# A change to a kernel

A Trainium2 kernel in raw Bass. Each change is traced through the code before it is run; then its result is given, and at the end why.

## The inputs

From the reference program:

~~~python
kernel_name = 'mk_seq_preln_d1_jaxref_r4_11a00e'
~~~

The reference program's inputs, by name, type and shape:

~~~text
L0_attn_x: float32 [2, 2048, 1024]
L0_attn_Wq_d: float32 [1024, 12]
L0_attn_bq_d: float32 [12]
L0_attn_W_qk: float32 [12, 128]
L0_attn_b_qk: float32 [128]
L0_attn_Wkv_d: float32 [1024, 4]
L0_attn_bkv_d: float32 [4]
L0_attn_Wv_u: float32 [4, 1024]
L0_attn_bv_u: float32 [1024]
L0_attn_Wo: float32 [1024, 1024]
L0_attn_bo: float32 [1024]
L0_ffn_lora_A: float32 [8, 16, 1024]
L0_ffn_lora_B: float32 [8, 1024, 16]
L0_ffn_W: float32 [1024, 1024]
L0_ffn_bias: float32 [1024]
L0_ffn_lora_weights: float32 [8]
~~~

## The kernel

This version passes the check below. Parts that the changes do not touch are left out, as marked.

~~~python
from contextlib import ExitStack
import concourse.bass as bass
from concourse import mybir
F32 = mybir.dt.float32
F32R = mybir.dt.float32r
BF16 = mybir.dt.bfloat16
I32 = mybir.dt.int32
ALU = mybir.AluOpType
ACT = mybir.ActivationFunctionType
AX = mybir.AxisListType
P = 128
N = 512
def build_block(nc, x, wq_d, bq_d, w_qk, b_qk, wkv_d, bkv_d, wv_u, bv_u, wo, bo,
                lora_a, lora_b, w_ffn, bias_ffn, lora_w, out):
    B, S, D = x.shape
    QL = wq_d.shape[1]
    L = wkv_d.shape[1]
    H = w_qk.shape[1] // L
    HD = wv_u.shape[1] // H
    NL, RANK = lora_a.shape[0], lora_a.shape[1]
    LORA_SCALE = 2.0
    EPS = 1e-5
    SCALE = L ** -0.5
    BOUND_LIMIT = 30.0
    T = B * S
    CHUNKS = T // N
    CB = S // N
    TT = N // P
    KT = S // P
    KB = D // P
    G4 = H // 4
    W5 = L + 1
    PARTS = 3
    ROWS = PARTS * W5
    QROW = 96
# ... lines 36 to 38 left out
    qd = nc.dram_tensor("q_parts", [H, ROWS, T], BF16, kind="Internal").ap()
    with ExitStack() as ctx:
        def sb(name, shape, dt):
            return ctx.enter_context(nc.sbuf_tensor(name, shape, dt))
        def sem(name):
            return ctx.enter_context(nc.semaphore(name))
        ps = ctx.enter_context(nc.psum_tensor("ps", [P, 8, N], F32))
        ident = sb("ident", [P, P], F32)
# ... lines 47 to 56 left out
        lora_bt = sb("lora_bt", [P, D], F32)
# ... lines 58 to 66 left out
        AREA = 2 * KB * D
        area_at = nc.sbuf_base
        area = sb("area", [P, AREA], F32)
        w_eff = nc.alloc_sbuf_tensor_at("w_eff", [P, 2, KB, D], F32R, offset=area_at)
# ... lines 71 to 75 left out
        CW = 3 * W5
# ... lines 77 to 79 left out
        probs = sb("probs", [P, 2, 4 * N], F32)
        q_parts = nc.alloc_sbuf_tensor_at("q_parts_sb", [P, 2, PARTS, N], BF16, offset=probs_at)
        lat = nc.alloc_sbuf_tensor_at("lat", [P, 2, N], F32, offset=probs_at + 4 * PARTS * N)
        down_part = nc.alloc_sbuf_tensor_at("down_part", [P, N], F32, offset=probs_at + 4 * (PARTS + 2) * N)
        part_b = nc.alloc_sbuf_tensor_at("part_b", [P, 2, N], BF16, offset=probs_at + 4 * (PARTS + 3) * N)
        part_f = sb("part_f", [P, 2, N], F32)
# ... lines 86 to 99 left out
        shift_min = sb("shift_min", [P, B + 1], F32)
        tight_f = sb("tight_f", [1, 1], F32)
        tight = sb("tight", [1, 1], I32)
# ... lines 103 to 105 left out
        w_stage = [y, xn]
# ... lines 107 to 126 left out
        v_set, v_ln, v_lat, v_shift, v_rec, v_hi = (sem(n) for n in ("v_set", "v_ln", "v_lat", "v_shift", "v_rec", "v_hi"))
        prep_ps = sem("prep_ps")
        prep_ok = sem("prep_ok")
# ... lines 130 to 134 left out
        down_done = sem("down_done")
        part_ready = sem("part_ready")
        spread_ps = sem("spread_ps")
# ... lines 138 to 144 left out
        p_own = sem("p_own")
        q_split = sem("q_split")
        q_stored = [sem("q_stored0"), sem("q_stored1")]
# ... lines 148 to 151 left out
        shift_split = sem("shift_split")
# ... lines 153 to 155 left out
        tight_ps = sem("tight_ps")
        tight_ok = sem("tight_ok")
# ... lines 158 to 163 left out
        m_split = sem("m_split")
        m_read = sem("m_read")
        m_stored = sem("m_stored")
        q_loaded = [sem("q_loaded0"), sem("q_loaded1")]
        s_ready = sem("s_ready")
        exp_done = sem("exp_done")
        pv_done = sem("pv_done")
# ... lines 171 to 184 left out
        W_IN = 6 * 16
        LORA_IN = (6 + KB) * 16
        PAIRS = 2 * KT
        UNITS = 2 * TT
        START = 2
        START_AT_2 = (t_moved, lat_ready, caug_ready, q_read, lat_split, caug_ps, q_ps, part_ready, spread_ps,
                      t_ready, ffn_moved, y_ready, proj_ready, o_back, ffn_ready)
        Q_STORES = 16 * PARTS
        SHIFTS = 16 * PARTS * CHUNKS
        SCORE_SLOTS = 3
        SUMS, SHARED = 6, 7
        TILE_STEPS = 2 + 3 * KB
        TURN_AT = 18 + 2 * TILE_STEPS
        TILE_AT = [18, 18 + TILE_STEPS, TURN_AT + 2, TURN_AT + 2 + TILE_STEPS]
        STORE_AT = [min(-(-(at + TILE_STEPS) // KT), G4 - 1) for at in TILE_AT]
        LOAD_AT = [min(g + 1, G4 - 1) for g in STORE_AT]
        PREP_LORA, PREP_VO, PREP_PART, PREP_BIAS, PREP_W = 2, 4, 6, 8, 10
        PREP_ALL = PREP_W + 2 * KB
        @block.sync
        def _(sp):
            for s in START_AT_2:
# ... lines 206 to 208 left out
            def first_tiles(half):
                for t in range(TT):
                    sp.dma_start(x_tiles[half][:, t, :], x_t[half * TT + t]).then_inc(x_in[half][t], 16)
# ... lines 212 to 225 left out
            def load_tiles(c, half):
                for t in range(TT):
                    sp.wait_ge(xn_ready, c * TT + t + 1)
                    sp.dma_start(x_tiles[half][:, t, :], x_t[(c + 2) * TT + t]).then_inc(x_in[half][t], 16)
            def store_q(c, slot):
                sp.wait_ge(q_split, c + 1)
                for k in range(PARTS):
                    sp.dma_start(qd[:, k * W5:k * W5 + L, bass.ds(c * N, N)], q_parts[:, slot, k, :]).then_inc(q_stored[slot], 16)
            for half in range(2):
                load_tiles(half, half)
# ... lines 236 to 239 left out
            def store_shifts(b):
                sp.wait_ge(shift_split, b + 1)
                for j in range(CB):
                    for k in range(PARTS):
                        sp.dma_start(qd[:, k * W5 + L, (b * CB + j) * N:(b * CB + j + 1) * N],
                                     shift_parts[32 * j:32 * j + H, k, :]).then_inc(shift_stored, 16)
            def load_q(c, g, slot, done):
                src = qd[bass.ds(g * 4, 4), :, bass.ds(c * N, N)].rearrange("h r n -> r h n")
                for j in range(PARTS):
                    sp.dma_start(q_in[32 * j:32 * j + ROWS, slot], src).then_inc(done, 16)
            for c in (CHUNKS - 4, CHUNKS - 3):
                store_q(c, c % 2)
            store_shifts(0)
            for c in (CHUNKS - 2, CHUNKS - 1):
                store_q(c, c % 2)
            for slot in range(2):
                sp.wait_ge(q_stored[slot], Q_STORES * (1 + CHUNKS // 2))
            sp.wait_ge(shift_stored, SHIFTS // 2)
            sp.wait_ge(q_zero, 1)
            load_q(0, 0, 0, q_loaded[0])
            store_shifts(1)
            sp.wait_ge(shift_stored, SHIFTS)
            sp.wait_ge(tight_ok, 1)
            with sp.If(sp.value_load(tight[:, :], min_val=0, max_val=1) < 1):
                with sp.Fori(0, CHUNKS) as c:
# ... lines 265 to 269 left out
                    for k in range(PARTS):
                        sp.dma_start(qd[:, k * W5 + L, bass.ds(c * N, N)], shift_parts[0:H, k, :]).then_inc(m_stored, 16)
                    sp.wait_ge(m_stored, PARTS * 16)
                    sp.sem_inc(m_stored, -PARTS * 16)
                sp.wait_ge(q_loaded[0], PARTS * 16)
                sp.sem_inc(q_loaded[0], -PARTS * 16)
                load_q(0, 0, 0, q_loaded[0])
            sp.wait_ge(t_ready, START + CHUNKS * KB)
            sp.dma_start(wv_in, wv_u).then_inc(lora_in, 16)
            for a in range(KB):
# ... lines 280 to 284 left out
            def load_w():
                for half in range(2):
                    sp.wait_ge(prep_ps, PREP_PART + half)
                    sp.dma_start(w_stage[half][:, :, :], w_ffn[half * 4 * P:(half + 1) * 4 * P, :]
                                 .rearrange("(a p) n -> p a n", p=P)).then_inc(stage_in[half], 16)
            def load_x(c, t, first):
                if first:
                    sp.wait_ge(prep_ps, PREP_W + KB - 1)
                else:
                    sp.wait_ge(out_done[t], c * 16)
                sp.dma_start(y[:, t, :], x_t[c * TT + t]).then_inc(x_back[t], 16)
            def store_out(p, t):
                sp.wait_ge(ffn_moved, START + (p * TT + t + 1) * 2)
                sp.dma_start(out_t[p * TT + t], y[:, t, :]).then_inc(out_done[t], 16)
            def beside_attention(c, first, last):
                for g in range(G4):
                    if not (first and g == 0):
                        sp.wait_ge(s_ready, PAIRS * (c * G4 + g))
                    if g < G4 - 1:
                        load_q(c, g + 1, (g + 1) % 2, q_loaded[(g + 1) % 2])
# ... lines 305 to 324 left out
        def _(pool):
            pool.memset(ident[:, :], 0.0).then_inc(pool_zero, 1)
            pool.wait_ge(pool_zero, 1)
            pool.affine_select(out=ident[:, :], in_=ident[:, :], compare_op=ALU.not_equal, fill=1.0, base=0,
                               pattern=[[-1, P]], channel_multiplier=1).then_inc(const_ok, 1)
            pool.memset(ones[:, :], 1.0).then_inc(const_ok, 1)
            pool.memset(w_down[:, :, :], 0.0).then_inc(const_ok, 1)
            pool.memset(spread[:, :], 0.0).then_inc(const_ok, 1)
            pool.memset(key_t[:, :], 0.0).then_inc(const_ok, 1)
            pool.memset(c_wide[:, :, :], 0.0).then_inc(const_ok, 1)
            pool.memset(q_in[:, :, :, :], 0.0).then_inc(q_zero, 1)
            with pool.Fori(0, CHUNKS // 2) as i:
                for slot in range(2):
                    cols = bass.ds((i * 2 + slot) * N, N)
                    rest, parts = part_f[:, 1, :], q_parts[:, slot]
                    pool.wait_ge(q_here[slot], 2)
                    pool.tensor_tensor(rest, q_f32[:, cols], parts[:, 0, :], ALU.subtract).then_inc(p_own, 1)
                    pool.wait_ge(p_own, 1)
                    pool.tensor_copy(parts[:, 1, :], rest).then_inc(p_own, 1)
                    pool.wait_ge(p_own, 2)
                    pool.tensor_tensor(parts[:, 2, :], rest, parts[:, 1, :], ALU.subtract).then_inc(p_own, 1)
                    pool.wait_ge(p_own, 3)
                    pool.sem_inc(q_here[slot], -2)
                    pool.sem_inc(p_own, -3)
                    pool.sem_inc(q_split, 1)
            pool.wait_ge(prep_ok, PREP_W)
            with pool.Fori(0, CHUNKS) as c:
                for t in range(TT):
                    pool.wait_ge(x_back[t], (c + 1) * 16)
                    pool.tensor_tensor(y[:, t, :], y[:, t, :], attn_bias[:, :], ALU.add).then_inc(xb_ready, 1)
                for t in range(TT):
                    pool.wait_ge(xn_ready, (CHUNKS + c) * TT + t + 1)
                    pool.tensor_tensor(y[:, t, :], y[:, t, :], ffn_bias[:, :], ALU.add).then_inc(yb_ready, 1)
        @block.scalar
        def _(act):
            act.sem_inc(down_done, KB)
            def normalise(c, slot, t):
                if t == 0:
                    act.wait_ge(norm_ready, c + 1)
                nc.scalar.activation(xn_tiles[slot][:, t, :], x_tiles[slot][:, t, :], ACT.Identity,
                                     bias=nw[:, slot, 2, t:t + 1], scale=nw[:, slot, 3, t:t + 1]).then_inc(xn_ready, 1)
            def move_turned(c, kb):
                act.wait_ge(t_ready, START + c * KB + kb + 1)
                act.wait_ge(down_done, c * KB + kb + 1)
                nc.scalar.activation(x_turned[:, kb, :], ps[:, kb % 4, :], ACT.Copy).then_inc(t_moved, 1)
            def move_latents(c, slot):
                act.wait_ge(lat_split, START + c - 1)
                act.wait_ge(spread_ps, START + c + 1)
                nc.scalar.activation(lat[:, slot, :], ps[:, 5, :], ACT.Identity, bias=down_bias[:, 0:1]
                                     ).then_inc(lat_ready, 1)
            def move_products(c, slot, rounds):
                act.wait_ge(caug_ps, START + c + 1)
                nc.scalar.activation(c_wide[:, bass.ds(c * TT, TT), CW:CW + W5],
                                     ps[:, 6, :].rearrange("p (t m) -> p t m", t=TT)[:, :, 0:W5], ACT.Copy
                                     ).then_inc(caug_ready, 1)
                act.wait_ge(q_stored[slot], Q_STORES * (rounds + 1))
                act.wait_ge(q_ps, START + c + 1)
                nc.scalar.activation(q_parts[:, slot, 0, :], ps[:, 7, :], ACT.Identity, bias=bqk_sb[:, 1:2], scale=SCALE
                                     ).then_inc(q_here[slot], 1)
                nc.scalar.activation(q_f32[:, bass.ds(c * N, N)], ps[:, 7, :], ACT.Identity, bias=bqk_sb[:, 1:2], scale=SCALE
                                     ).then_inc(q_here[slot], 1)
                nc.scalar.activation(q_abs[:, bass.ds(c, 1), :].rearrange("p a n -> p (a n)"), ps[:, 7, :], ACT.Abs,
                                     bias=bqk_sb[:, 1:2], scale=SCALE).then_inc(q_read, 1)
            def move_chunk(c, slot, rounds, first=False, last=False):
                for kb in range(KB):
                    move_turned(c, kb)
                    if kb == 1 and not first:
                        move_latents(c - 1, 1 - slot)
                    if kb == 4 and not first:
                        move_products(c - 1, 1 - slot, rounds)
                    if kb in (2, 3, 5, 6) and not last:
                        if kb == 2 and not first:
                            act.wait_ge(t_ready, START + c * KB)
                        normalise(c + 1, 1 - slot, (2, 3, 5, 6).index(kb))
                act.wait_ge(spread_ps, START + c)
                act.wait_ge(down_done, (c + 2) * KB)
                nc.scalar.activation(down_part[:, :], ps[:, 4, :], ACT.Copy).then_inc(part_ready, 1)
            for t in range(TT):
                normalise(0, 0, t)
            act.wait_ge(down_ok, 3)
            move_chunk(0, 0, 0, first=True)
            with act.Fori(0, CHUNKS // 2 - 1) as i:
                for half in range(2):
                    move_chunk(i * 2 + half + 1, 1 - half, i)
            move_chunk(CHUNKS - 1, 1, CHUNKS // 2 - 1, last=True)
            move_latents(CHUNKS - 1, 1)
            move_products(CHUNKS - 1, 1, CHUNKS // 2 - 1)
            act.wait_ge(tight_ok, 1)
            with act.If(act.value_load(tight[:, :], min_val=0, max_val=1) < 1):
                with act.Fori(0, CHUNKS) as c:
                    nc.scalar.activation(lat[:, 0, :], q_f32[:, bass.ds(c * N, N)], ACT.Abs).then_inc(m_abs, 1)
                    act.wait_ge(m_used, 1)
                    act.sem_inc(m_used, -1)
            def exps(c, first):
                for g in range(G4):
                    for kt in range(KT):
                        for pair in range(2):
                            i = 2 * kt + pair
                            act.wait_ge(s_ready, (c * G4 + g) * PAIRS + i + 1)
                            if pair == 0 and not (first and g == 0 and kt < 2):
                                act.wait_ge(pv_done, (c * G4 + g) * KT + kt - 1)
                            nc.scalar.activation(probs[:, kt % 2, bass.ts(pair, 2 * N)],
                                                 ps[:, 2 * (i % SCORE_SLOTS):2 * (i % SCORE_SLOTS) + 2, :]
                                                 .rearrange("p a n -> p (a n)"),
                                                 ACT.Exp).then_inc(exp_done, 1)
# ... lines 430 to 433 left out
        def _(pe):
            pe.wait_ge(w_in, W_IN)
            pe.wait_ge(const_ok, 6)
            pe.wait_ge(down_ok, 1)
            nc.tensor.matmul(ps[:, 7, 0:1], bias_row, ones[0:1, 0:1], start=True, stop=True).then_inc(bias_ps, 1)
            pe.wait_ge(down_ok, 3)
            def turn_x(c, slot, kb):
                if kb >= 4:
                    pe.wait_ge(t_moved, START + c * KB + kb - 3)
                for t in range(TT):
                    last = nc.tensor.transpose(ps[:, kb % 4, bass.ts(t, P)], xn_tiles[slot][:, t, bass.ts(kb, P)], ident[:, :])
                last.then_inc(t_ready, 1)
            def down(c, k):
                pe.wait_ge(t_moved, START + c * KB + k + 1)
                if k == 0:
                    pe.wait_ge(part_ready, START + c)
                i = k % 4
                nc.tensor.matmul(ps[32 * i:32 * i + 32, 4, :], w_down[:, k, :], x_turned[:, k, :], start=(k < 4), stop=(k >= 4)
                                 ).then_inc(down_done, 1)
            def sum_parts(c):
                if isinstance(c, int) and c == CHUNKS - 3:
                    pe.wait_ge(bound_w_ready, 1)
                if isinstance(c, int) and c == CHUNKS - 2:
                    pe.wait_ge(shift_split, 1)
                pe.wait_ge(part_ready, START + c + 1)
                pe.wait_ge(lat_ready, START + c)
                nc.tensor.matmul(ps[:, 5, :], spread[:, :], down_part[:, :], start=True, stop=True).then_inc(spread_ps, 1)
            def use_latents(c, slot):
                pe.wait_ge(lat_ready, START + c + 1)
                pe.wait_ge(caug_ready, START + c)
                for t in range(TT):
                    last = nc.tensor.transpose(ps[:, 6, bass.ts(t, P)], lat[:, slot, bass.ts(t, P)], ident[:, :])
                last.then_inc(caug_ps, 1)
                pe.wait_ge(q_read, START + c)
                nc.tensor.matmul(ps[:, 7, :], wqk_sb[QROW:QROW + QL, :], lat[QROW:QROW + QL, slot, :], start=True, stop=True
                                 ).then_inc(q_ps, 1)
            def largest(b):
                pe.wait_ge(c_max_ready, b + 1)
                nc.tensor.matmul(ps[:, 5, 0:1], sel_latent[:, :], c_maxb[:, b:b + 1], start=True, stop=True
                                 ).then_inc(bound_w_ps, 1)
            def bounds(b):
                pe.wait_ge(bound_w_ready, b + 1)
                for j in range(CB):
                    last = nc.tensor.matmul(ps[32 * j:32 * j + H, 5, :], bound_w[:, b, :], q_abs[:, b * CB + j, :],
                                            start=True, stop=True)
                last.then_inc(bound_ps, 1)
            def stage1(c, slot, first):
                pe.wait_ge(xn_ready, (c + 1) * TT)
                for kb in range(KB + 2):
                    if kb < KB:
                        turn_x(c, slot, kb)
                    if kb == 1 and not first:
                        sum_parts(c - 1)
                    if kb == 4 and not first:
                        use_latents(c - 1, 1 - slot)
                    if kb == 5 and isinstance(c, int) and c == CHUNKS - 3:
                        largest(0)
# ... lines 491 to 505 left out
            pe.wait_ge(min_ready, 1)
            nc.tensor.matmul(ps[0:1, 7, 0:P], shift_min[:, B:B + 1], ident[:, :], start=True, stop=True).then_inc(tight_ps, 1)
            pe.wait_ge(tight_ok, 1)
            with pe.If(pe.value_load(tight[:, :], min_val=0, max_val=1) < 1):
                for b in range(B):
                    with pe.Fori(b * CB, (b + 1) * CB) as c:
                        with pe.Fori(0, G4):
                            pe.wait_ge(m_loaded, PARTS * 16)
                            pe.sem_inc(m_loaded, -PARTS * 16)
                            for u in range(4 * TT):
# ... lines 516 to 526 left out
                        pe.sem_inc(m_abs, -1)
                        nc.tensor.matmul(ps[0:H, 6, :], bound_w[:, b, :], lat[:, 0, :], start=True, stop=False).then_inc(m_used, 1)
                        for t in range(TT):
                            last = nc.tensor.matmul(ps[0:H, 6, bass.ts(t, P)], row_max[:, t, :], ident[:, :],
                                                    start=False, stop=(t == TT - 1))
                        last.then_inc(m_sum_ps, 1)
                        pe.wait_ge(m_split, c + 1)
            def free_bank(m):
                pe.wait_ge(prep_ok, m)
            def turn_values():
                pe.wait_ge(lora_in, LORA_IN)
                for g in range(G4):
                    nc.tensor.transpose(ps[:, SHARED, bass.ts(g, L)], wv_in[:, bass.ts(g, P)], ident[0:L, 0:L])
                nc.tensor.transpose(ps[:, SHARED, G4 * L:G4 * L + G4], bv_rows, ident[0:G4, 0:G4]).then_inc(prep_ps, 1)
            def turn_lora(m):
                free_bank(m)
                for a in range(4):
                    last = nc.tensor.transpose(ps[:, SHARED, bass.ts(a, P)],
                                               lora_b_sb[:, (m - PREP_LORA) * 4 + a].rearrange("p n r -> p (n r)"), ident[:, :])
                last.then_inc(prep_ps, 1)
            def times_wo(m, weights, odd):
                half = m % 2
                if odd == 0:
                    free_bank(m)
                    pe.wait_ge(stage_in[half], 16)
                for g in range(odd, G4, 2):
                    i = g // 2
                    last = nc.tensor.matmul(ps[32 * i:32 * i + 32, SHARED, :], weights[:, g, :],
                                            w_stage[half][:, g // 2, bass.ts(g % 2, N)], start=(odd == 0), stop=(odd == 1))
                if odd == 1:
                    last.then_inc(prep_ps, 1)
            def sum_bias(m):
                free_bank(m)
                nc.tensor.matmul(ps[:, SHARED, :], ones[:, :], part_f[:, m % 2, :], start=True, stop=True
                                 ).then_inc(prep_ps, 1)
            def turn_w(k):
                m, kb, half = PREP_W + k, k % KB, k // KB
                free_bank(m)
                pe.wait_ge(stage_in[half], 32)
                if k == 4:
                    pe.wait_ge(o_normed, 1)
                for a in range(4):
                    nc.tensor.matmul(ps[:, SHARED, bass.ts(a, P)], w_stage[half][:, a, bass.ts(kb, P)], ident[:, :],
                                     start=(a == 0), stop=False)
            def add_lora(k):
                nc.tensor.matmul(ps[:, SHARED, :], lora_a_sb[:, bass.ts(k % KB, P)],
                                 lora_bt[:, bass.ts(k // KB, N)], start=False, stop=True).then_inc(prep_ps, 1)
            def prepare(g, kt):
                if g == 0 and kt == 3:
                    turn_values()
                if g == 0 and kt in (6, 9):
                    turn_lora(PREP_LORA + kt // 9)
                if g == 1 and kt % 2 == 0:
                    times_wo(PREP_VO + kt // 4, lv if kt < 8 else bv_wide, kt // 2 % 2)
                if g == 2 and kt in (4, 8):
                    sum_bias(PREP_BIAS + kt // 8)
                k, step = divmod((g - 3) * KT + kt, 5)
                if g >= 3 and step == 0:
                    turn_w(k)
                if g >= 3 and step == 2:
                    add_lora(k)
            def scores(c, b, g, kt, pair, first):
                i, at = 2 * kt + pair, 2 * ((2 * kt + pair) % SCORE_SLOTS)
                if i >= SCORE_SLOTS:
                    pe.wait_ge(exp_done, (c * G4 + g) * PAIRS + i - SCORE_SLOTS + 1)
                elif i < 2 and not (first and g == 0):
                    pe.wait_ge(exp_done, (c * G4 + g) * PAIRS - 1 + i)
                for h in (0, 1):
                    last = nc.tensor.matmul(ps[:, at + h, :], key_t[:, bass.ts(b * KT + kt, P)], q_in[:, g % 2, 2 * pair + h, :],
                                            start=True, stop=True)
                last.then_inc(s_ready, 1)
            def values(c, b, g, kt):
                at = CW - W5 * (g % 4)
                pe.wait_ge(exp_done, (c * G4 + g) * PAIRS + 2 * kt + 2)
                for h in range(4):
                    last = nc.tensor.matmul(ps[32 * h:32 * h + 32, SUMS, :], c_wide[:, b * KT + kt, at:at + 32],
                                            probs[:, kt % 2, bass.ts(h, N)], start=(kt == 0 and g % 4 == 0),
                                            stop=(kt == KT - 1 and g % 4 == 3))
                last.then_inc(pv_done, 1)
            def turn_o(c, half):
                pe.wait_ge(o_moved, 2 * c + half + 1)
                for t in range(TT):
                    last = nc.tensor.transpose(ps[:, SHARED, bass.ts(t, P)], o_sb[:, bass.ts(t, P)], ident[:, :])
                last.then_inc(o_turned, 1)
            THREE = ((0, 0), (0, 1), (1, 0))
            def turn_back(p):
                pe.wait_ge(o_normed, (p + 1) * 2)
                for t in range(TT):
                    last = nc.tensor.transpose(ps[:, SHARED, bass.ts(t, P)], o_q[:, t, :], ident[:, :])
                last.then_inc(o_back, 1)
            def project(p, t, n, bank):
                for i, (a, b) in enumerate(THREE):
                    last = nc.tensor.matmul(ps[:, bank, :], o_t[:, a, bass.ts(t, P)], w_vo[:, b, bass.ts(n, N)],
                                            start=(i == 0), stop=(i == 2))
                last.then_inc(proj_ready, 1)
            def turn_xn(p, t, u, bank):
                pe.wait_ge(xn_ready, (CHUNKS + p) * TT + t + 1)
                for a in range(4):
                    last = nc.tensor.transpose(ps[:, bank, bass.ts(a, P)], xn[:, t, bass.ts(4 * u + a, P)], ident[:, :])
                last.then_inc(t_ready, 1)
            def dense(p, t, half, kb, bank):
                for i, (a, b) in enumerate(THREE):
                    last = nc.tensor.matmul(ps[:, bank, :], xn_t[:, t % 2, a, kb, :], w_eff[:, b, kb, bass.ts(half, N)],
                                            start=(kb + i == 0), stop=(kb == KB - 1 and i == 2))
                if kb == KB - 1:
                    last.then_inc(ffn_ready, 1)
            def dense_beside(c, g, kt):
                p = c - 1
                if g == 0 and kt == 4:
                    turn_back(p)
                if g == 0 and 6 <= kt < 6 + 2 * TT:
                    t, n = divmod(kt - 6, 2)
                    if kt == 6:
                        pe.wait_ge(o_t_ready, p + 1)
                    else:
                        pe.wait_ge(y_ready, START + (p * TT + t) * 2 + n)
                    project(p, t, n, SHARED)
                for t in range(TT):
                    step = g * KT + kt - TILE_AT[t]
                    if step == 0:
                        if t == 2:
                            pe.wait_ge(o_normed, 2 * c + 1)
                        elif t:
                            pe.wait_ge(ffn_moved, START + (p * TT + t) * 2)
                        turn_xn(p, t, 0, SHARED)
                    elif step == 1:
                        pe.wait_ge(t_moved, START + CHUNKS * KB + (p * TT + t) * 2 + 1)
                        turn_xn(p, t, 1, SHARED)
                    elif 3 <= step < TILE_STEPS and step % 3 < 2:
                        half, kb = divmod((step - 3) // 3 * 2 + step % 3, KB)
                        if kb == 0 and half == 0:
                            pe.wait_ge(t_moved, START + CHUNKS * KB + (p * TT + t + 1) * 2)
                        elif kb == 0:
                            pe.wait_ge(ffn_moved, START + (p * TT + t) * 2 + 1)
                        dense(p, t, half, kb, SHARED)
            def attention(c, b, first):
                for g in range(G4):
                    pe.wait_ge(q_loaded[g % 2], (c * (G4 // 2) + g // 2 + 1) * 16 * PARTS)
                    for kt in range(KT):
                        for pair in range(2):
                            scores(c, b, g, kt, pair, first)
                        if kt == 0 and g:
                            values(c, b, g - 1, KT - 1)
                        elif kt:
                            if kt == 1 and g % 4 == 0 and not (first and g == 0):
                                pe.wait_ge(o_moved, 2 * c + g // 4)
                            values(c, b, g, kt - 1)
                        if kt == 2 and g == 0 and not first:
                            pe.wait_ge(ffn_moved, START + (c - 1) * TT * 2)
                            turn_o(c - 1, 1)
                        if first and kt == 3 and g == 4:
                            pe.wait_ge(prep_ok, PREP_W + 4)
                            turn_o(c, 0)
                        if not first and g * KT + kt == TURN_AT:
                            pe.wait_ge(ffn_moved, START + ((c - 1) * TT + 2) * 2)
                            turn_o(c, 0)
                        if first:
                            prepare(g, kt)
                        else:
                            dense_beside(c, g, kt)
                values(c, b, G4 - 1, KT - 1)
            attention(0, 0, True)
            pe.wait_ge(prep_ok, PREP_ALL)
            with pe.Fori(1, CB) as c:
                attention(c, 0, False)
            with pe.Fori(CB, CHUNKS) as c:
                attention(c, 1, False)
            p = CHUNKS - 1
            turn_o(p, 1)
            turn_back(p)
            pe.wait_ge(exp_done, CHUNKS * G4 * PAIRS)
            pe.wait_ge(o_t_ready, p + 1)
            def project_last(t):
                if t >= 2:
                    pe.wait_ge(y_ready, START + (p * TT + t - 1) * 2)
                for n in range(2):
                    project(p, t, n, 2 * (t % 2) + n)
            def turn_last(t):
                for u in range(2):
                    if t:
                        pe.wait_ge(t_moved, START + CHUNKS * KB + (p * TT + t - 1) * 2 + u + 1)
                    turn_xn(p, t, u, 4 + u)
# ... lines 709 to 724 left out
        def _(dve):
            class Chain:
                def __init__(self, s):
                    self.sem, self.n = s, 0
                def put(self, ins):
                    self.n += 1
                    ins.then_inc(self.sem, 1)
                def wait(self):
                    dve.wait_ge(self.sem, self.n)
                def then(self, ins):
                    self.put(ins)
                    self.wait()
                def end(self):
                    self.wait()
                    dve.sem_inc(self.sem, -self.n)
            def measure(ch, tile, t):
                for n in range(2):
                    ch.put(nc.vector.bn_stats(stats[:, t, n, :], tile[:, t, bass.ts(n, N)]))
# ... lines 743 to 757 left out
            def normalise(tiles=range(TT)):
                for t in tiles:
                    nc.vector.tensor_scalar(xn[:, t, :], y[:, t, :], mv[:, t, 0:1], nw[:, 0, 3, t:t + 1],
                                            ALU.subtract, ALU.mult).then_inc(xn_ready, 1)
            def split_shift(rows, bank, done, smallest=None, then=None):
                ch = Chain(v_shift)
                shift, shift_r = shift_f[0:rows, 0, :], shift_f[0:rows, 1, :]
                parts = shift_parts[0:rows]
                ch.then(nc.vector.tensor_scalar(shift, ps[0:rows, bank, :], -1.0, None, ALU.mult))
                if smallest is not None:
                    ch.then(nc.vector.tensor_reduce(smallest, shift, AX.X, ALU.min))
                if then:
                    then()
                ch.then(nc.vector.tensor_copy(parts[:, 0, :], shift))
                ch.then(nc.vector.tensor_tensor(shift_r, shift, parts[:, 0, :], ALU.subtract))
                ch.then(nc.vector.tensor_copy(parts[:, 1, :], shift_r))
                ch.end()
                nc.vector.tensor_tensor(parts[:, 2, :], shift_r, parts[:, 1, :], ALU.subtract).then_inc(done, 1)
            def split_three_pass(high, low, bank_part, moved):
                ch = Chain(v_hi)
                ch.then(nc.vector.tensor_copy(high, bank_part))
                ch.end()
                nc.vector.tensor_tensor(low, bank_part, high.bitcast(F32), ALU.subtract).then_inc(moved, 1)
            def statistics(rounds, half):
                ch = Chain(v_ln)
                for t in range(TT):
                    dve.wait_ge(x_in[half][t], rounds * 16)
                    measure(ch, x_tiles[half], t)
                deviations(ch, half)
                nc.vector.scalar_tensor_tensor(out=nw[:, half, 2, :], in0=mv[:, :, 0], scalar=-1.0, in1=nw[:, half, 3, :],
                                               op0=ALU.mult, op1=ALU.mult).then_inc(norm_ready, 1)
# ... lines 789 to 803 left out
            def largest(b):
                dve.wait_ge(lat_split, START + (b + 1) * CB)
                nc.vector.tensor_reduce(c_maxb[:, b:b + 1], c_max[:, bass.ts(b, CB)], AX.X, ALU.max).then_inc(c_max_ready, 1)
            def weigh(b):
                dve.wait_ge(bound_w_ps, b + 1)
                nc.vector.tensor_scalar(bound_w[:, b, :], head_of_row[:, :], ps[:, 5, 0:1], None, ALU.mult
                                        ).then_inc(bound_w_ready, 1)
            def both_smallest():
                nc.vector.tensor_reduce(shift_min[:, B:B + 1], shift_min[:, 0:B], AX.X, ALU.min).then_inc(min_ready, 1)
            statistics(1, 0)
            dve.wait_ge(const_ok, 6)
            ch = Chain(v_set)
            ch.put(nc.vector.memset(bias_row, 0.0))
# ... lines 817 to 858 left out
            weigh(1)
            dve.wait_ge(shift_split, 1)
            dve.wait_ge(shift_stored, SHIFTS // 2)
            dve.wait_ge(bound_ps, 2)
            split_shift(P, 5, shift_split, shift_min[:, 1:2], both_smallest)
            dve.wait_ge(tight_ps, 1)
            ch = Chain(v_set)
            ch.then(nc.vector.tensor_reduce(tight_f[:, :], ps[0:1, 7, 0:P], AX.X, ALU.min))
            ch.end()
            nc.vector.tensor_scalar(tight[:, :], tight_f[:, :], -BOUND_LIMIT, None, ALU.is_ge).then_inc(tight_ok, 1)
            dve.wait_ge(tight_ok, 1)
            with dve.If(dve.value_load(tight[:, :], min_val=0, max_val=1) < 1):
                dve.wait_ge(shift_stored, SHIFTS)
                with dve.Fori(0, CHUNKS) as c:
# ... lines 873 to 881 left out
                    split_shift(H, 6, m_split)
            dve.wait_ge(prep_ps, 1)
            nc.vector.tensor_copy(wvbv_t, ps[:, SHARED, 0:G4 * L + G4]).then_inc(prep_ok, 1)
            ch = Chain(v_set)
            ch.put(nc.vector.memset(lv[:, :, :], 0.0))
            ch.put(nc.vector.memset(bv_wide[:, :, :], 0.0))
            ch.wait()
            ch.end()
            dve.wait_ge(prep_ok, 1)
            for g in range(G4):
                for h in range(4):
                    at = 16 * (g % 2) + L * h
                    nc.vector.tensor_copy(lv[32 * h:32 * h + 32, g, at:at + L], wv_t[32 * h:32 * h + 32, g, :])
            nc.vector.tensor_copy(bv_wide[:, :, 0:1], bv_col.unsqueeze(2)).then_inc(prep_ok, 1)
            for half in range(2):
                m = PREP_LORA + half
                dve.wait_ge(prep_ps, m)
                nc.vector.tensor_scalar(lora_bt[:, bass.ts(half, N)], ps[:, SHARED, :], coef, LORA_SCALE,
                                        ALU.mult, ALU.mult).then_inc(prep_ok, 1)
            for half in range(2):
                m = PREP_VO + half
                dve.wait_ge(prep_ps, m)
                split_three_pass(w_vo[:, 0, bass.ts(half, N)], w_vo[:, 1, bass.ts(half, N)], ps[:, SHARED, :], prep_ok)
            for half in range(2):
                m = PREP_PART + half
                dve.wait_ge(prep_ps, m)
                nc.vector.tensor_copy(part_f[:, m % 2, :], ps[:, SHARED, :]).then_inc(prep_ok, 1)
            for half in range(2):
                m = PREP_BIAS + half
                dve.wait_ge(prep_ps, m)
                nc.vector.tensor_tensor(attn_bias[:, bass.ts(half, N)], ps[:, SHARED, :], attn_bias[:, bass.ts(half, N)],
                                        ALU.add).then_inc(prep_ok, 1)
            def move_w(k):
                m, kb, cols = PREP_W + k, k % KB, bass.ts(k // KB, N)
                dve.wait_ge(prep_ps, m)
                split_three_pass(w_eff[:, 0, kb, cols], w_eff[:, 1, kb, cols], ps[:, SHARED, :], prep_ok)
            def move_o(c, half, first=False):
                dve.wait_ge(pv_done, (c * 2 + half + 1) * 4 * KT)
                if not first:
                    dve.wait_ge(o_turned, c * 2 + half)
                nc.vector.tensor_copy(o_sb[:, :], ps[:, SUMS, :]).then_inc(o_moved, 1)
            def norm_o(c, half):
                dve.wait_ge(o_turned, c * 2 + half + 1)
                dve.wait_ge(o_back, START + c)
                turned = ps[:, SHARED, :].rearrange("p (t h m) -> p t h m", t=TT, h=4)[:, :, :, 0:4 * W5]
                turned = turned.rearrange("p t h (g d) -> p t h g d", d=W5)
                nc.vector.reciprocal(recip[:, :, :, :], turned[:, :, :, :, L]).then_inc(v_rec, 1)
                dve.wait_ge(v_rec, c * 2 + half + 1)
                for t in range(TT):
                    last = nc.vector.tensor_tensor(
                        o_q[:, t, 64 * half:64 * half + 64].rearrange("p (g h d) -> p h g d", h=4, d=L),
                        turned[:, t, :, :, 0:L], recip[:, t, :, :].unsqueeze(3).to_broadcast([P, 4, 4, L]), ALU.mult)
                last.then_inc(o_normed, 1)
            def split_o(p):
                dve.wait_ge(proj_ready, START + p * 2 * TT)
                dve.wait_ge(o_back, START + p + 1)
                split_three_pass(o_t[:, 0, :], o_t[:, 1, :], ps[:, SHARED, :], o_t_ready)
            def residual(p, t, banks, ch):
                dve.wait_ge(xb_ready, p * TT + t + 1)
                for n in range(2):
                    dve.wait_ge(proj_ready, START + (p * TT + t) * 2 + n + 1)
                    nc.vector.tensor_tensor(y[:, t, bass.ts(n, N)], ps[:, banks[n], :], y[:, t, bass.ts(n, N)], ALU.add
                                            ).then_inc(y_ready, 1)
                dve.wait_ge(y_ready, START + (p * TT + t + 1) * 2)
                measure(ch, y, t)
            def move_xn(p, t, banks):
                dve.wait_ge(ffn_ready, START + (p * TT + max(t - 1, 0)) * 2)
                for u in range(2):
                    dve.wait_ge(t_ready, START + CHUNKS * KB + (p * TT + t) * 2 + u + 1)
                    split_three_pass(xn_t[:, t % 2, 0, 4 * u:4 * u + 4, :].rearrange("p a n -> p (a n)"),
                                     xn_t[:, t % 2, 1, 4 * u:4 * u + 4, :].rearrange("p a n -> p (a n)"),
                                     ps[:, banks[u], :], t_moved)
            def add_dense(p, t, half, bank=SHARED):
                dve.wait_ge(yb_ready, p * TT + t + 1)
                dve.wait_ge(ffn_ready, START + (p * TT + t) * 2 + half + 1)
                nc.vector.tensor_tensor(y[:, t, bass.ts(half, N)], ps[:, bank, :], y[:, t, bass.ts(half, N)], ALU.add
                                        ).then_inc(ffn_moved, 1)
# ... lines 959 to 1001 left out
_INS = ["L0_attn_x", "L0_attn_Wq_d", "L0_attn_bq_d", "L0_attn_W_qk", "L0_attn_b_qk", "L0_attn_Wkv_d", "L0_attn_bkv_d",
        "L0_attn_Wv_u", "L0_attn_bv_u", "L0_attn_Wo", "L0_attn_bo", "L0_ffn_lora_A", "L0_ffn_lora_B", "L0_ffn_W",
        "L0_ffn_bias", "L0_ffn_lora_weights"]
def kernel(**inputs):
# ... lines 1006 to 1011 left out
    for name in _INS:
        a = _np.ascontiguousarray(inputs[name])
        arrays[f"in_{name}_dram"] = a
        args.append(nc.dram_tensor(f"in_{name}_dram", a.shape, _mybir.dt.from_np(a.dtype), kind="ExternalInput").ap())
    shape = inputs["L0_attn_x"].shape
    args.append(nc.dram_tensor("out_0_dram", shape, F32, kind="ExternalOutput").ap())
# ... lines 1018 to 1021 left out
~~~

## The check

Each version is built for the chip and then run in the instruction-level simulator with its race detector on. The run must end, and the outputs must be finite and agree with the reference within bounds. A version can fail by a data race, a semaphore race, a deadlock, NaN or inf, wrong values, a read of memory that it has not written, or a refusal by the build. The simulator fills memory that was never written with NaN and refuses most reads of bytes that still belong to an earlier tile.

## Change 1, to the kernel above

~~~diff
--- before.py
+++ after.py
@@ -164,6 +164,7 @@
         m_split = sem("m_split")
         m_read = sem("m_read")
         m_stored = sem("m_stored")
+        m_reloaded = sem("m_reloaded")
         q_loaded = [sem("q_loaded0"), sem("q_loaded1")]
         s_ready = sem("s_ready")
         exp_done = sem("exp_done")
@@ -199,7 +200,7 @@
         STORE_AT = [min(-(-(at + TILE_STEPS) // KT), G4 - 1) for at in TILE_AT]
         LOAD_AT = [min(g + 1, G4 - 1) for g in STORE_AT]
         PREP_LORA, PREP_VO, PREP_PART, PREP_BIAS, PREP_W = 2, 4, 6, 8, 10
-        PREP_ALL = PREP_W + 2 * KB
+        PREP_ALL = PREP_W + 4 * KB
         @block.sync
         def _(sp):
             for s in START_AT_2:
@@ -250,14 +251,15 @@
             for c in (CHUNKS - 4, CHUNKS - 3):
                 store_q(c, c % 2)
             store_shifts(0)
-            for c in (CHUNKS - 2, CHUNKS - 1):
-                store_q(c, c % 2)
-            for slot in range(2):
-                sp.wait_ge(q_stored[slot], Q_STORES * (1 + CHUNKS // 2))
+            sp.wait_ge(q_stored[0], Q_STORES * (CHUNKS // 2))
             sp.wait_ge(shift_stored, SHIFTS // 2)
             sp.wait_ge(q_zero, 1)
             load_q(0, 0, 0, q_loaded[0])
+            for c in (CHUNKS - 2, CHUNKS - 1):
+                store_q(c, c % 2)
             store_shifts(1)
+            for slot in range(2):
+                sp.wait_ge(q_stored[slot], Q_STORES * (1 + CHUNKS // 2))
             sp.wait_ge(shift_stored, SHIFTS)
             sp.wait_ge(tight_ok, 1)
             with sp.If(sp.value_load(tight[:, :], min_val=0, max_val=1) < 1):
@@ -272,8 +274,7 @@
                     sp.wait_ge(m_stored, PARTS * 16)
                     sp.sem_inc(m_stored, -PARTS * 16)
                 sp.wait_ge(q_loaded[0], PARTS * 16)
-                sp.sem_inc(q_loaded[0], -PARTS * 16)
-                load_q(0, 0, 0, q_loaded[0])
+                load_q(0, 0, 0, m_reloaded)
             sp.wait_ge(t_ready, START + CHUNKS * KB)
             sp.dma_start(wv_in, wv_u).then_inc(lora_in, 16)
             for a in range(KB):
@@ -289,7 +290,7 @@
                                  .rearrange("(a p) n -> p a n", p=P)).then_inc(stage_in[half], 16)
             def load_x(c, t, first):
                 if first:
-                    sp.wait_ge(prep_ps, PREP_W + KB - 1)
+                    sp.wait_ge(prep_ps, PREP_W + 2 * KB - 1)
                 else:
                     sp.wait_ge(out_done[t], c * 16)
                 sp.dma_start(y[:, t, :], x_t[c * TT + t]).then_inc(x_back[t], 16)
@@ -385,20 +386,23 @@
                                      ).then_inc(q_here[slot], 1)
                 nc.scalar.activation(q_abs[:, bass.ds(c, 1), :].rearrange("p a n -> p (a n)"), ps[:, 7, :], ACT.Abs,
                                      bias=bqk_sb[:, 1:2], scale=SCALE).then_inc(q_read, 1)
+            def move_parts(c):
+                act.wait_ge(spread_ps, START + c)
+                act.wait_ge(down_done, (c + 2) * KB)
+                nc.scalar.activation(down_part[:, :], ps[:, 4, :], ACT.Copy).then_inc(part_ready, 1)
             def move_chunk(c, slot, rounds, first=False, last=False):
                 for kb in range(KB):
                     move_turned(c, kb)
-                    if kb == 1 and not first:
+                    if kb == 0 and not first:
+                        move_parts(c - 1)
+                    if kb == 2 and not first:
                         move_latents(c - 1, 1 - slot)
-                    if kb == 4 and not first:
+                    if kb == 6 and not first:
                         move_products(c - 1, 1 - slot, rounds)
-                    if kb in (2, 3, 5, 6) and not last:
-                        if kb == 2 and not first:
+                    if kb in (1, 3, 4, 5) and not last:
+                        if kb == 1 and not first:
                             act.wait_ge(t_ready, START + c * KB)
-                        normalise(c + 1, 1 - slot, (2, 3, 5, 6).index(kb))
-                act.wait_ge(spread_ps, START + c)
-                act.wait_ge(down_done, (c + 2) * KB)
-                nc.scalar.activation(down_part[:, :], ps[:, 4, :], ACT.Copy).then_inc(part_ready, 1)
+                        normalise(c + 1, 1 - slot, (1, 3, 4, 5).index(kb))
             for t in range(TT):
                 normalise(0, 0, t)
             act.wait_ge(down_ok, 3)
@@ -407,6 +411,7 @@
                 for half in range(2):
                     move_chunk(i * 2 + half + 1, 1 - half, i)
             move_chunk(CHUNKS - 1, 1, CHUNKS // 2 - 1, last=True)
+            move_parts(CHUNKS - 1)
             move_latents(CHUNKS - 1, 1)
             move_products(CHUNKS - 1, 1, CHUNKS // 2 - 1)
             act.wait_ge(tight_ok, 1)
@@ -484,7 +489,7 @@
                         turn_x(c, slot, kb)
                     if kb == 1 and not first:
                         sum_parts(c - 1)
-                    if kb == 4 and not first:
+                    if kb == 5 and not first:
                         use_latents(c - 1, 1 - slot)
                     if kb == 5 and isinstance(c, int) and c == CHUNKS - 3:
                         largest(0)
@@ -531,6 +536,7 @@
                                                     start=False, stop=(t == TT - 1))
                         last.then_inc(m_sum_ps, 1)
                         pe.wait_ge(m_split, c + 1)
+                pe.wait_ge(m_reloaded, PARTS * 16)
             def free_bank(m):
                 pe.wait_ge(prep_ok, m)
             def turn_values():
@@ -560,22 +566,23 @@
                 nc.tensor.matmul(ps[:, SHARED, :], ones[:, :], part_f[:, m % 2, :], start=True, stop=True
                                  ).then_inc(prep_ps, 1)
             def turn_w(k):
-                m, kb, half = PREP_W + k, k % KB, k // KB
-                free_bank(m)
+                kb, half = k % KB, k // KB
+                free_bank(PREP_W + 2 * k)
                 pe.wait_ge(stage_in[half], 32)
                 if k == 4:
                     pe.wait_ge(o_normed, 1)
                 for a in range(4):
-                    nc.tensor.matmul(ps[:, SHARED, bass.ts(a, P)], w_stage[half][:, a, bass.ts(kb, P)], ident[:, :],
-                                     start=(a == 0), stop=False)
-            def add_lora(k):
+                    last = nc.tensor.transpose(ps[:, SHARED, bass.ts(a, P)], w_stage[half][:, a, bass.ts(kb, P)], ident[:, :])
+                last.then_inc(prep_ps, 1)
+            def lora_update(k):
+                free_bank(PREP_W + 2 * k + 1)
                 nc.tensor.matmul(ps[:, SHARED, :], lora_a_sb[:, bass.ts(k % KB, P)],
-                                 lora_bt[:, bass.ts(k // KB, N)], start=False, stop=True).then_inc(prep_ps, 1)
+                                 lora_bt[:, bass.ts(k // KB, N)], start=True, stop=True).then_inc(prep_ps, 1)
             def prepare(g, kt):
-                if g == 0 and kt == 3:
+                if g == 0 and kt == 7:
                     turn_values()
-                if g == 0 and kt in (6, 9):
-                    turn_lora(PREP_LORA + kt // 9)
+                if g == 0 and kt in (9, 12):
+                    turn_lora(PREP_LORA + kt // 12)
                 if g == 1 and kt % 2 == 0:
                     times_wo(PREP_VO + kt // 4, lv if kt < 8 else bv_wide, kt // 2 % 2)
                 if g == 2 and kt in (4, 8):
@@ -584,7 +591,7 @@
                 if g >= 3 and step == 0:
                     turn_w(k)
                 if g >= 3 and step == 2:
-                    add_lora(k)
+                    lora_update(k)
             def scores(c, b, g, kt, pair, first):
                 i, at = 2 * kt + pair, 2 * ((2 * kt + pair) % SCORE_SLOTS)
                 if i >= SCORE_SLOTS:
@@ -659,7 +666,8 @@
                         elif kb == 0:
                             pe.wait_ge(ffn_moved, START + (p * TT + t) * 2 + 1)
                         dense(p, t, half, kb, SHARED)
-            def attention(c, b, first):
+            def attention(c, b, b_before=None):
+                first = b_before is None
                 for g in range(G4):
                     pe.wait_ge(q_loaded[g % 2], (c * (G4 // 2) + g // 2 + 1) * 16 * PARTS)
                     for kt in range(KT):
@@ -667,6 +675,8 @@
                             scores(c, b, g, kt, pair, first)
                         if kt == 0 and g:
                             values(c, b, g - 1, KT - 1)
+                        elif kt == 0 and not first:
+                            values(c - 1, b_before, G4 - 1, KT - 1)
                         elif kt:
                             if kt == 1 and g % 4 == 0 and not (first and g == 0):
                                 pe.wait_ge(o_moved, 2 * c + g // 4)
@@ -675,7 +685,7 @@
                             pe.wait_ge(ffn_moved, START + (c - 1) * TT * 2)
                             turn_o(c - 1, 1)
                         if first and kt == 3 and g == 4:
-                            pe.wait_ge(prep_ok, PREP_W + 4)
+                            pe.wait_ge(prep_ok, PREP_W + 8)
                             turn_o(c, 0)
                         if not first and g * KT + kt == TURN_AT:
                             pe.wait_ge(ffn_moved, START + ((c - 1) * TT + 2) * 2)
@@ -684,13 +694,14 @@
                             prepare(g, kt)
                         else:
                             dense_beside(c, g, kt)
-                values(c, b, G4 - 1, KT - 1)
-            attention(0, 0, True)
+            attention(0, 0)
             pe.wait_ge(prep_ok, PREP_ALL)
             with pe.Fori(1, CB) as c:
-                attention(c, 0, False)
-            with pe.Fori(CB, CHUNKS) as c:
-                attention(c, 1, False)
+                attention(c, 0, 0)
+            attention(CB, 1, 0)
+            with pe.Fori(CB + 1, CHUNKS) as c:
+                attention(c, 1, 1)
+            values(CHUNKS - 1, B - 1, G4 - 1, KT - 1)
             p = CHUNKS - 1
             turn_o(p, 1)
             turn_back(p)
@@ -808,8 +819,13 @@
                 dve.wait_ge(bound_w_ps, b + 1)
                 nc.vector.tensor_scalar(bound_w[:, b, :], head_of_row[:, :], ps[:, 5, 0:1], None, ALU.mult
                                         ).then_inc(bound_w_ready, 1)
-            def both_smallest():
+            def judge():
                 nc.vector.tensor_reduce(shift_min[:, B:B + 1], shift_min[:, 0:B], AX.X, ALU.min).then_inc(min_ready, 1)
+                dve.wait_ge(tight_ps, 1)
+                ch = Chain(v_set)
+                ch.then(nc.vector.tensor_reduce(tight_f[:, :], ps[0:1, 7, 0:P], AX.X, ALU.min))
+                ch.end()
+                nc.vector.tensor_scalar(tight[:, :], tight_f[:, :], -BOUND_LIMIT, None, ALU.is_ge).then_inc(tight_ok, 1)
             statistics(1, 0)
             dve.wait_ge(const_ok, 6)
             ch = Chain(v_set)
@@ -860,12 +876,7 @@
             dve.wait_ge(shift_split, 1)
             dve.wait_ge(shift_stored, SHIFTS // 2)
             dve.wait_ge(bound_ps, 2)
-            split_shift(P, 5, shift_split, shift_min[:, 1:2], both_smallest)
-            dve.wait_ge(tight_ps, 1)
-            ch = Chain(v_set)
-            ch.then(nc.vector.tensor_reduce(tight_f[:, :], ps[0:1, 7, 0:P], AX.X, ALU.min))
-            ch.end()
-            nc.vector.tensor_scalar(tight[:, :], tight_f[:, :], -BOUND_LIMIT, None, ALU.is_ge).then_inc(tight_ok, 1)
+            split_shift(P, 5, shift_split, shift_min[:, 1:2], judge)
             dve.wait_ge(tight_ok, 1)
             with dve.If(dve.value_load(tight[:, :], min_val=0, max_val=1) < 1):
                 dve.wait_ge(shift_stored, SHIFTS)
@@ -912,9 +923,16 @@
                 nc.vector.tensor_tensor(attn_bias[:, bass.ts(half, N)], ps[:, SHARED, :], attn_bias[:, bass.ts(half, N)],
                                         ALU.add).then_inc(prep_ok, 1)
             def move_w(k):
-                m, kb, cols = PREP_W + k, k % KB, bass.ts(k // KB, N)
+                m, kb, cols = PREP_W + 2 * k, k % KB, bass.ts(k // KB, N)
+                base = part_f[:, k % 2, :]
                 dve.wait_ge(prep_ps, m)
-                split_three_pass(w_eff[:, 0, kb, cols], w_eff[:, 1, kb, cols], ps[:, SHARED, :], prep_ok)
+                nc.vector.tensor_copy(base, ps[:, SHARED, :]).then_inc(prep_ok, 1)
+                dve.wait_ge(prep_ok, m + 1)
+                dve.wait_ge(prep_ps, m + 1)
+                ch = Chain(v_set)
+                ch.then(nc.vector.tensor_tensor(base, ps[:, SHARED, :], base, ALU.add))
+                ch.end()
+                split_three_pass(w_eff[:, 0, kb, cols], w_eff[:, 1, kb, cols], base, prep_ok)
             def move_o(c, half, first=False):
                 dve.wait_ge(pv_done, (c * 2 + half + 1) * 4 * KT)
                 if not first:
~~~

### Trace

1. Hunks in order.
 - New semaphore `m_reloaded`. `PREP_ALL` grows from `PREP_W + 2*KB` to `PREP_W + 4*KB`.
 - sp: `load_q(0, 0, 0, q_loaded[0])` moves ahead of the last two `store_q` calls and of the full `q_stored` waits. Before it stands only `q_stored[0] >= Q_STORES * (CHUNKS // 2)`. The reload inside the If counts on `m_reloaded`.
 - `load_x` waits for `PREP_W + 2*KB - 1`.
 - act: `move_parts(c-1)` goes to kb 0 of the next chunk, latents to kb 2, products to kb 6, normalise to kb 1, 3, 4, 5.
 - pe: `use_latents` goes to kb 5. `m_reloaded` is awaited in the If. `turn_w` becomes transposes, and `lora_update` becomes its own group in bank 7. The `prepare` slots shift.
 - pe: the last `values` of a chunk moves to kt 0 of the next chunk. `attention(CB, 1, 0)` is peeled.
 - dve: `judge` runs inside `split_shift`. `move_w` adds through `part_f`.

2. Sizes. `kt // 4` in `PREP_VO + kt // 4` must give 4..7, so KT = 16. `move_o` waits for multiples of `4 * KT` twice per chunk, so G4 = 8. With `shift_parts[32 * j:...]` bounding CB to 4, CB = 4; B = 2 gives CHUNKS = 8. KB = 8.

3. Do the prep counts agree? `prep_ok` is 10 after the bias pair. `move_w(k)` raises it to 11+2k by the copy and to 12+2k by the split, so k = 15 gives 42 = `PREP_ALL`. `prep_ps` is 9 after `sum_bias(9)`; `turn_w(0)` gives 10 and `lora_update(0)` 11, which match `m` and `m + 1` in `move_w`. `turn_w(k)` frees on 10+2k and `lora_update` on 11+2k, so bank 7 is copied out before each rewrite. `load_x` waits for 25, `lora_update(7)`, which follows the last read of `w_stage[0]` by `turn_w(7)` (24). At g 4, kt 3, PE is at step 19, k = 3, already past `lora_update(3)`; `PREP_W + 8` = 18 is the end of `move_w(3)`. The counts hold.

4. Is `part_f` free when `move_w(0)` writes half 0? It waits for `prep_ps >= 10`, and `sum_bias` raised it to 8 and 9 by completion. For k+2, the wait on `prep_ps` passes through `free_bank`, hence through the low split of k. The in-place add is awaited through `ch.end()`, and the copy through `prep_ok, m + 1`. Operands are one PSUM and one SBUF, then two SBUF tensors starting in one quadrant. The Trainium skill warns that a same-engine read after write needs a semaphore; these waits supply it.

5. Do the act and pe reorderings cycle? Take c = 3. act kb 0: `move_turned(3,0)`, then `move_parts(2)` needs `spread_ps` START+2 (`sum_parts(1)`, earlier) and `down_done` 32 (8 credit plus chunks 0..2). That releases PE's `sum_parts(2)` at kb 1. PE then turns 2, act moves it and does `move_latents(2)` on `spread_ps` START+3, and `use_latents(2)` at kb 5 waits for `lat_ready` START+3. `turn_x(4)` and `turn_x(5)` need t_moved of kb 0 and 1 only. act's kb 6 needs `turn_x(6)`, after `use_latents`, and only then moves products. No cycle shows there. Whether the DVE loop issues `statistics` ahead of `split_latents` is in omitted lines, so that stays open; normalise now precedes latents on act.

6. Deferred `values`. At c, kt 0, it follows both score pairs and waits for `exp_done` of (8(c-1)+7)*32+32 = 256c. act at g 0, kt 0 needs `pv_done` 128c-1, reached before; at kt 1 it needs 128c, which this call supplies. `o_moved, 2 * c` at kt 1 precedes the next start in SUMS. For c = 4, `attention(CB, 1, 0)` reads the old batch's `c_wide` through `b_before` 0, and the tail call uses B-1. The chain closes.

7. `m_reloaded`: `q_loaded[0]` keeps its 48 from the first load, and the second load counts elsewhere, awaited by PE inside the same condition. The earlier clear that stood unordered with PE's later wait is gone.

8. The early load of chunk 0: are its bytes in `qd`? `q_stored[0]` starts with one Q_STORES of credit, since `move_products(0, 0, 0)` waits for 48. The new wait is 48*4 = 192, so chunks 0, 2 and 4 have landed and chunk 6 is not yet issued. Shift rows of batch 0 are covered by `SHIFTS // 2`. The source bytes are ready.

9. What else did the removed position order? `q_parts` is placed at `probs_at`, 2*3*512*2 = 6144 bytes per partition; `lat` follows at `4 * PARTS * N` = 6144. Taking `probs_at` as the base of `probs`, which its name and the overlay chain give (its line is omitted), `probs[:, 0]` covers 8192 bytes. The first exp writes `bass.ts(0, 1024)`, bytes 0..4095: all of `q_parts` slot 0 (0..3071) and the first part of slot 1. The second pair covers the rest.

10. Before the change: exp waits for `s_ready`, scores wait for `q_loaded[0] >= 48`, and that load was issued after `q_stored[slot] >= Q_STORES * 5` for both slots. So every store had read `q_parts` before any exp, and every Pool split had ended.

11. After it: does another path carry that order? sp issues the load, then `store_q(6)` and `store_q(7)`. The full `q_stored` waits now gate only sp's own later work. act's own `q_stored` waits reach `Q_STORES * 4` with rounds = 3, so the last store of each slot is not covered. `tight_ok` depends on `bound_ps` 2, `min_ready` and `tight_ps`; the bound reads `q_abs`, which act writes itself, not Pool's parts. `judge` moreover raises `tight_ok` before the shift parts are finished. The four omitted lines after `exps` follow its body, which has only the `s_ready` and `pv_done` waits. PE's printed lines show no wait on `q_split` or `q_stored` before scores; part of `stage1` and its calls is omitted.

12. By hand: act finishes chunk 7's `q_parts`, `q_f32`, `q_abs`. Pool then does subtract, copy, subtract into slot 1 and raises `q_split` to 8; sp issues three DMAs that read slot 1. In parallel PE forms the bounds, DVE judges, PE scores with `q_in` already loaded, and act writes exp into `probs[:, 0]`. Nothing printed orders that write after Pool's writes to slot 1 or the DMA reads of chunks 6 and 7. Sharing sp's queue with the load gives nothing: the Trainium skill's DMA page makes the completion semaphore the ordering a kernel author has, and here the load was even issued first.

13. Weighing: the prep counts, the deferred values and the chunk reordering close on printed lines, apart from the DVE order in step 5. The fault met first is the exp write over `q_parts` while the last splits and stores may be pending. Its run-time gap may be narrow, and an omitted wait could still cover it, but on the printed lines the accesses are unordered. The forecast is a data race.

Verdict before the run: it fails with a data race (chance of passing: 32 in 100).

### Result

The version failed with a data race.

~~~text
RaceCondition: Single-core race (core 0)
WRITE(probs) without proper synchronization with prior op READ(q_parts_sb_51) which is Pool instruction #36, but this WRITE is only synchronized with Pool instructions through #34.
Prior Instruction I-689 :  PL TensorTensor out=[dt.float32@part_f_set+512:[[1024, 128], [1, 512]]] in=[dt.float32@area_set:R[Pool_tmp_696][[16384, 128], [1, 512]], dt.bfloat16@q_parts_sb_51_set:[[3072, 128], [1, 512]]] op=AluOpType.subtract  update:S[p_own]++1
Current Instruction I-1074 : ACT Activation wait:S[s_ready]>=1 out=[dt.float32@probs_set:[[4096, 128], [1, 1024]]] in=[dt.float32@ps_set:[[4096, 128], [1, 1024]], 0, 1, 0] func=ActivationFunctionType.Exp  update:S[exp_done]++1
~~~

## Trying a fix

Steps 9 to 12 found this fault: I-689 is Pool's first `ALU.subtract` on `q_parts`, I-1074 the first exp after `s_ready` 1. Both slots' last stores read those bytes too, so ACT must wait for full `q_stored` counts; moving the load back would undo the change.

~~~diff
--- before.py
+++ after.py
@@ -421,4 +421,6 @@
                     act.wait_ge(m_used, 1)
                     act.sem_inc(m_used, -1)
+            for slot in range(2):
+                act.wait_ge(q_stored[slot], Q_STORES * (1 + CHUNKS // 2))
             def exps(c, first):
                 for g in range(G4):
~~~

Each full count of 240 follows the last three stores of its slot, and those follow `q_split` and so Pool's reads and writes. Both therefore precede every exp. No later increment disturbs the counts, and the stores need nothing from exp, so no cycle arises. Left-out overlays and the DVE order are the remaining risk: `tight_ok` now rises before the shift split ends, and the first race may have hidden a fault in the deferred `values` or the new `move_w`. Chance of passing: 80 in 100.

The patched version passed the check.

The run confirms that the reported race is gone and that the version passes the check with the other hunks of change 1 in place; it was not run on a chip. The patch cures the fault and keeps the early load. What it gives up is any overlap of the first exps with the last stores. The same two waits in PE before its first `scores` would also close it, but would hold back more, so the try's "must" for ACT is too strong. Moving the load back would undo only that hunk, not the whole change as the try says. No hunk was tested alone.

## Why change 1 failed

The rule, from the code and the message, is that in this kernel an engine's write to overlaid bytes needs a semaphore path from every earlier read or write of those bytes by another engine or by a DMA. In the starting kernel that path ran through sp: it waited for 48*5 = 240 on both slots before the first `load_q`, and that load gates scores, `s_ready` and exp.

A chip is exposed too: the Trainium skill, in its architecture overview, calls the engines independent and unsynchronised access to the same memory a real hazard. Neither version was run on a chip, so whether corruption would occur there is not known.

The trace in hindsight. Steps 9 to 12 decided it, and they hold. Step 12 followed slot 1 for Pool, while the message names slot 0's first subtract; the same missing path covers both. Two side remarks are loose: step 1's "only" passes over the waits on `shift_stored` and `q_zero` that also stand before the load, and in step 2 it is the sum `PREP_VO + kt // 4`, not `kt // 4` alone, that gives 4..7.

Step 9 took `probs_at` as the base of `probs`; the message settles that the two overlap. The doubt in steps 11 and 13, that an omitted wait might cover the pair, is settled against such a wait. Step 5 left the DVE order open; the patched version passes with that order unchanged, so no deadlock appeared in the simulator. The trace named no second fault, and the run showed none. The reads by the last stores, which it added beside Pool's, are covered by the same two waits.

To carry over. When a load is issued earlier, list the waits that stood before it and ask which later accesses relied on them through it; overlaid buffers need that check for every other engine and DMA that may still read or write the old contents.
